# A change to a kernel

A Trainium2 kernel in Tile for eight cores. Each change is traced through the code before it is run; then its result is given, and at the end why.

## The inputs

From the reference program:

~~~python
kernel_name = 'mk_seq_preln_d1_jaxref_r8_46ca5b'
~~~

The reference program's inputs, by name, type and shape, before any split over the cores:

~~~text
L0_attn_x: bfloat16 [8, 512, 128]
L0_attn_Wk: bfloat16 [128, 128]
L0_attn_bk: bfloat16 [128]
L0_attn_Wv: bfloat16 [128, 512]
L0_attn_bv: bfloat16 [512]
L0_attn_Wf: bfloat16 [512, 128]
L0_attn_bf: bfloat16 [128]
L0_ffn_w_q: bfloat16 [128, 512]
L0_ffn_w_k: bfloat16 [128, 512]
L0_ffn_w_gate: bfloat16 [128, 64]
L0_ffn_value_experts: bfloat16 [8, 8, 128, 64]
L0_ffn_output_experts: bfloat16 [8, 8, 64, 128]
~~~

## The kernel

This version passes the check below.

~~~python
from concourse import mybir
F32 = mybir.dt.float32
BF = mybir.dt.bfloat16
HF = mybir.dt.float16
ALU = mybir.AluOpType
ACT = mybir.ActivationFunctionType
AX = mybir.AxisListType
def input_shard_spec():
    return {"L0_attn_x": (("core_a", "core_b", "hbm"), None, None)}
def kernel(tc, ins, outs):
    nc = tc.nc
    out = outs[0]
    x_d = ins["L0_attn_x"]
    NT = 4
    gdram = nc.dram_tensor("gate_rows", [NT, 64, 128], BF)
    from contextlib import ExitStack
    with ExitStack() as es:
        cst = es.enter_context(tc.sbuf_pool(name="cst", bufs=1))
        per = es.enter_context(tc.sbuf_pool(name="per", bufs=1))
        gp = es.enter_context(tc.sbuf_pool(name="gp", bufs=2))
        g1p = es.enter_context(tc.sbuf_pool(name="g1p", bufs=1))
        wk = es.enter_context(tc.sbuf_pool(name="wk", bufs=2))
        pp = es.enter_context(tc.sbuf_pool(name="pp", bufs=6))
        ps_sc = es.enter_context(tc.psum_pool(name="ps_sc", bufs=2))
        ps_a2 = es.enter_context(tc.psum_pool(name="ps_a2", bufs=2))
        ps_one = es.enter_context(tc.psum_pool(name="ps_one", bufs=1))
        ps_py = es.enter_context(tc.psum_pool(name="ps_py", bufs=2))
        xb = cst.tile([128, NT, 128], BF, name="xb")
        nc.sync.dma_start(out=xb[:, 0, :], in_=x_d[0, 0:128, :])
        Wk = cst.tile([128, 128], BF, name="Wk")
        nc.scalar.dma_start(out=Wk[:], in_=ins["L0_attn_Wk"][:, :])
        Wv = cst.tile([128, 512], BF, name="Wv")
        nc.sync.dma_start(out=Wv[:], in_=ins["L0_attn_Wv"][:, :])
        bias = cst.tile([128, 768], BF, name="bias")
        nc.vector.memset(bias[:], 0.0)
        nc.scalar.dma_start(out=bias[0:1, 0:128], in_=ins["L0_attn_bk"][:].unsqueeze(0))
        nc.scalar.dma_start(out=bias[0:1, 128:640], in_=ins["L0_attn_bv"][:].unsqueeze(0))
        nc.scalar.dma_start(out=bias[0:1, 640:768], in_=ins["L0_attn_bf"][:].unsqueeze(0))
        nc.sync.dma_start(out=xb[:, 1:NT, :], in_=x_d[0, 128:512, :].rearrange("(t p) d -> p t d", p=128))
        e0 = cst.tile([128, 128], BF, name="e0")
        nc.vector.memset(e0[:], 0.0)
        nc.vector.memset(e0[0:1, :], 1.0)
        Wf = cst.tile([128, 4, 128], BF, name="Wf")
        nc.sync.dma_start(out=Wf[:], in_=ins["L0_attn_Wf"][:, :].rearrange("(c p) d -> p c d", p=128))
        Wf32 = cst.tile([128, 4, 128], F32, name="Wf32")
        Wg = cst.tile([128, 64], BF, name="Wg")
        nc.sync.dma_start(out=Wg[:], in_=ins["L0_ffn_w_gate"][:, :])
        Wq2 = cst.tile([128, 512], BF, name="Wq2")
        nc.sync.dma_start(out=Wq2[:], in_=ins["L0_ffn_w_q"][:, :])
        Wk2 = cst.tile([128, 512], BF, name="Wk2")
        nc.sync.dma_start(out=Wk2[:], in_=ins["L0_ffn_w_k"][:, :])
        VE = cst.tile([128, 8, 8, 64], BF, name="VE")
        for e in range(8):
            nc.sync.dma_start(out=VE[:, :, e, :], in_=ins["L0_ffn_value_experts"][e, :, :, :].rearrange("h d k -> d h k"))
        OE = cst.tile([128, 4, 8, 128], BF, name="OE")
        for h in range(8):
            nc.sync.dma_start(
                out=OE[64 * (h % 2) : 64 * (h % 2) + 64, h // 2, :, :],
                in_=ins["L0_ffn_output_experts"][:, h, :, :].rearrange("e k d -> k e d"),
            )
        ones_f = cst.tile([128, 128], F32, name="ones_f")
        nc.vector.memset(ones_f[:], 1.0)
        id_f = cst.tile([128, 128], F32, name="id_f")
        nc.gpsimd.affine_select(
            out=id_f[:], in_=ones_f[:], pattern=[[-1, 128]], compare_op=ALU.is_equal, fill=0.0, base=0, channel_multiplier=1
        )
        id_h = cst.tile([128, 128], HF, name="id_h")
        nc.vector.tensor_copy(id_h[:], id_f[:])
        id_b = cst.tile([128, 128], BF, name="id_b")
        nc.vector.tensor_copy(id_b[:], id_f[:])
        neg4 = cst.tile([128, 4, 128], BF, name="neg4")
        nc.vector.memset(neg4[:].rearrange("p a q -> p (a q)"), 0.0)
        nc.gpsimd.affine_select(
            out=neg4[:], in_=neg4[:], pattern=[[0, 4], [1, 128]], compare_op=ALU.is_ge, fill=-1e30, base=0, channel_multiplier=-1
        )
        mhalf = cst.tile([128, NT], F32, name="mhalf")
        nc.vector.memset(mhalf[:], -0.5)
        QM = [per.tile([128, 4, 4, 128], HF, name=f"QM{t}") for t in range(NT)]
        qM2 = [per.tile([128, 4, 2, 128], BF, name=f"qM2_{t}") for t in range(NT)]
        nc.vector.memset(QM[0][:].rearrange("p s j q -> p (s j q)").bitcast(F32), 0.0)
        KT = per.tile([128, NT, 4, 128], HF, name='KT')
        Qx = [per.tile([128, 16, 4, 8], HF, name=f"Qx{t}") for t in range(NT)]
        Kx = [per.tile([128, 16, 4, 8], HF, name=f"Kx{t}") for t in range(NT)]
        Vh = [per.tile([128, 16, 33], BF, name=f"Vh{t}") for t in range(NT)]
        Vl = [per.tile([128, 16, 32], BF, name=f"Vl{t}") for t in range(NT)]
        V2 = [per.tile([128, 8, 65], BF, name=f"V2_{t}") for t in range(NT)]
        def zero_pads(t):
            if t > 0:
                nc.gpsimd.memset(QM[t][:].rearrange("p s j q -> p (s j q)").bitcast(F32), 0.0)
            nc.gpsimd.memset(qM2[t][:].rearrange("p c j q -> p (c j q)").bitcast(F32), 0.0)
        def pads(t):
            nc.gpsimd.memset(Qx[t][:, :, 3, :], 0.0)
            nc.gpsimd.memset(Kx[t][:, :, 3, :], 0.0)
            nc.gpsimd.memset(Vh[t][:, :, 32:33], 1.0)
            nc.gpsimd.memset(V2[t][:, :, 64:65], 1.0)
        pads(0)
        kT2 = [per.tile([128, 4, 128], BF, name=f"kT2_{t}") for t in range(NT)]
        x2T_ = [per.tile([128, 2, 128], HF, name=f"x2T{t}") for t in range(NT)]
        gm_ = [per.tile([128, 8, 8], BF, name=f"gm{t}") for t in range(NT)]
        gmB = [None] * NT
        xx1 = [per.tile([128, 128], F32, name=f"xx1_{t}") for t in range(NT)]
        xn = [per.tile([128, 128], F32, name=f"xn{t}") for t in range(NT)]
        own = [per.tile([128, 128], BF, name=f"own{t}") for t in range(NT)]
        every = [per.tile([128, 8, 128], BF, name=f"every{t}") for t in range(NT)]
        def rstd_of(var, n, tag):
            ve = wk.tile([128, n], F32, name=f"ve_{tag}", tag=f"ve_{tag}")
            nc.vector.tensor_scalar(ve[:], var, 1e-5, None, op0=ALU.add)
            r = wk.tile([128, n], F32, name=f"r_{tag}", tag=f"r_{tag}")
            nc.gpsimd.tensor_tensor(r[:], ve[:], mhalf[:, 0:n], op=ALU.pow)
            return r
        mv1 = per.tile([128, NT, 2], F32, name="mv1")
        def ln1(ts):
            for t in ts:
                st = wk.tile([128, 6], F32, name="st", tag="st")
                nc.vector.bn_stats(st[:], xb[:, t, :])
                nc.vector.bn_aggr(mv1[:, t, :], st[:])
            return rstd_of(mv1[:, ts[0] : ts[-1] + 1, 1], len(ts), f"ln1{ts[0]}")
        def prologue(t, r1):
            x1 = wk.tile([128, 128], F32, name="x1", tag="x1")
            nc.vector.tensor_scalar(x1[:], xb[:, t, :], mv1[:, t, 0:1], r1, op0=ALU.subtract, op1=ALU.mult)
            nc.gpsimd.tensor_tensor(xx1[t][:], x1[:], xb[:, t, :], op=ALU.add)
            qx = Qx[t][:]
            xs = wk.tile([128, 2, 128], HF, name="xs", tag="xs")
            nc.vector.tensor_copy(xs[:, 0, :], x1[:])
            nc.vector.tensor_tensor(xs[:, 1, :], x1[:], xs[:, 0, :], op=ALU.subtract)
            xhv = xs[:, 0, :].rearrange("p (h d) -> p h d", d=8)
            cp = nc.vector.tensor_copy if t == 0 else nc.gpsimd.tensor_copy
            cp(qx[:, :, 0:2, :], xhv.unsqueeze(2).to_broadcast([128, 16, 2, 8]))
            cp(qx[:, :, 2, :], xs[:, 1, :].rearrange("p (h d) -> p h d", d=8))
            pt = ps_py.tile([128, 2, 128], HF, name="pt", tag="py")
            nc.tensor.transpose(pt[:, 0, :], xs[:, 0, :], id_h[:])
            nc.tensor.transpose(pt[:, 1, :], xs[:, 1, :], id_h[:])
            x1T = wk.tile([128, 2, 128], HF, name="x1T", tag="x1T")
            nc.scalar.copy(x1T[:], pt[:])
            pk = ps_py.tile([128, 128], F32, name="pk", tag="py")
            nc.tensor.matmul(pk[:], x1T[:, 0, :], Wk[:], start=True, stop=False)
            nc.tensor.matmul(pk[:], x1T[:, 1, :], Wk[:], start=False, stop=False)
            nc.tensor.matmul(pk[:], e0[:], bias[:, 0:128], start=False, stop=True)
            kx = Kx[t][:]
            pkv = pk[:].rearrange("p (h d) -> p h d", d=8)
            nc.vector.tensor_copy(kx[:, :, 0:4:2, :], pkv.unsqueeze(2).to_broadcast([128, 16, 2, 8]))
            nc.vector.tensor_tensor(kx[:, :, 1, :], pkv, kx[:, :, 0, :], op=ALU.subtract)
            qs = qx.rearrange("p (s j) a d -> p s (j a d)", s=4)
            ks = kx.rearrange("p (s j) a d -> p s (j a d)", s=4)
            pq = ps_py.tile([128, 4, 128], HF, name="pq", tag="py")
            for s in range(4):
                nc.tensor.transpose(pq[:, s, :], qs[:, s, :], id_h[:])
            if t == 0:
                for j in range(4):
                    (nc.scalar.copy if j % 2 else nc.vector.tensor_copy)(QM[t][32 * j : 32 * j + 32, :, j, :], pq[32 * j : 32 * j + 32, :, :])
            else:
                QT = wk.tile([128, 4, 128], HF, name="QT", tag="QT")
                nc.scalar.copy(QT[:], pq[:])
                for j in range(4):
                    nc.sync.dma_start(out=QM[t][32 * j : 32 * j + 32, :, j, :], in_=QT[32 * j : 32 * j + 32, :, :])
            pk2 = ps_py.tile([128, 4, 128], HF, name="pk2", tag="py")
            for s in range(4):
                nc.tensor.transpose(pk2[:, s, :], ks[:, s, :], id_h[:])
            nc.vector.tensor_copy(KT[:, t, :, :], pk2[:])
            pv = ps_py.tile([128, 512], F32, name="pv", tag="py")
            nc.tensor.matmul(pv[:], x1T[:, 0, :], Wv[:], start=True, stop=False)
            nc.tensor.matmul(pv[:], x1T[:, 1, :], Wv[:], start=False, stop=False)
            nc.tensor.matmul(pv[:], e0[:], bias[:, 128:640], start=False, stop=True)
            pvv = pv[:].rearrange("p (h d) -> p h d", d=32)
            nc.scalar.copy(Vh[t][:, :, 0:32], pvv)
            nc.vector.tensor_tensor(Vl[t][:], pvv, Vh[t][:, :, 0:32], op=ALU.subtract)
        cnt = [0]
        def attn1(t, o1):
            kbs = [t] + list(range(t))
            for u in range(2):
                acc = ps_one.tile([128, 8, 33], F32, name="acc", tag="acc1")
                for i, kb in enumerate(kbs):
                    for ss in range(2):
                        st_ = 2 * u + ss
                        sc = ps_sc.tile([128, 4, 128], F32, name="sc", tag="sc")
                        nc.tensor.matmul(sc[:], KT[:, kb, st_, :], QM[t][:, st_, :, :], start=True, stop=kb != t)
                        if kb == t:
                            nc.tensor.matmul(sc[:], id_b[:], neg4[:], start=False, stop=True)
                        p = pp.tile([128, 4, 128], F32, name="p", tag="p")
                        nc.scalar.activation(p[:], sc[:], ACT.Exp)
                        hi = p[:].bitcast(BF).rearrange("p h (q two) -> p h q two", two=2)[:, :, :, 1]
                        lo = pp.tile([128, 4, 128], BF, name="lo", tag="lo")
                        cnt[0] += 1
                        eng = nc.gpsimd if cnt[0] % 5 in (1, 3) else nc.vector
                        eng.tensor_tensor(lo[:], p[:], hi, op=ALU.subtract)
                        for j in range(4):
                            h = 4 * st_ + j
                            a = 4 * ss + j
                            first = i == 0 and a == 0
                            last = i == len(kbs) - 1
                            nc.tensor.matmul(acc[:, a, :], hi[:, j, :], Vh[kb][:, h, :], start=first, stop=False, skip_group_check=True)
                            nc.tensor.matmul(acc[:, a, 0:32], hi[:, j, :], Vl[kb][:, h, :], start=False, stop=False, skip_group_check=True)
                            nc.tensor.matmul(acc[:, a, :], lo[:, j, :], Vh[kb][:, h, :], start=False, stop=last, skip_group_check=True)
                rs = wk.tile([128, 8], F32, name="rs", tag="rs")
                nc.vector.reciprocal(rs[:], acc[:, :, 32])
                nc.vector.tensor_tensor(
                    o1[:, 8 * u : 8 * u + 8, :],
                    acc[:, :, 0:32],
                    rs[:].unsqueeze(2).to_broadcast([128, 8, 32]),
                    op=ALU.mult,
                )
        def gelu(o1, n):
            g = g1p.tile([128, n, 4, 128], F32, name="g", tag=f"g{n}")
            nc.scalar.activation(g[:].rearrange("p t c n -> p (t c n)"), o1.rearrange("p t h d -> p (t h d)"), ACT.Gelu)
            return g
        def post1(t, g):
            pg = ps_one.tile([128, 4, 128], F32, name="pg", tag="mm")
            for c in range(4):
                nc.tensor.transpose(pg[:, c, :], g[:, c, :], id_f[:])
            gT = wk.tile([128, 4, 128], F32, name="gT", tag="gT")
            nc.scalar.copy(gT[:], pg[:])
            pw = ps_one.tile([128, 128], F32, name="pw", tag="mm")
            nc.tensor.matmul(pw[:], e0[:], bias[:, 640:768], start=True, stop=False)
            for c in range(4):
                nc.tensor.matmul(pw[:], gT[:, c, :], Wf32[:, c, :], start=False, stop=c == 3)
            nc.vector.tensor_tensor(xn[t][:], pw[:], xx1[t][:], op=ALU.add)
        def gates(t):
            st = wk.tile([128, 6], F32, name="st2", tag="st")
            nc.vector.bn_stats(st[:], xn[t][:])
            mv = wk.tile([128, 2], F32, name="mv2", tag="mv2")
            nc.vector.bn_aggr(mv[:], st[:])
            r = rstd_of(mv[:, 1:2], 1, "ln2")
            x2 = wk.tile([128, 128], F32, name="x2", tag="x2")
            nc.vector.tensor_scalar(x2[:], xn[t][:], mv[:, 0:1], r[:], op0=ALU.subtract, op1=ALU.mult)
            x2s = wk.tile([128, 2, 128], HF, name="x2s", tag="x2s")
            nc.vector.tensor_copy(x2s[:, 0, :], x2[:])
            nc.vector.tensor_tensor(x2s[:, 1, :], x2[:], x2s[:, 0, :], op=ALU.subtract)
            pt = ps_one.tile([128, 2, 128], HF, name="pt2", tag="mm")
            nc.tensor.transpose(pt[:, 0, :], x2s[:, 0, :], id_h[:])
            nc.tensor.transpose(pt[:, 1, :], x2s[:, 1, :], id_h[:])
            x2T = x2T_[t]
            nc.vector.tensor_copy(x2T[:], pt[:])
            pl = ps_one.tile([128, 8, 8], F32, name="pl", tag="mm")
            plf = pl[:].rearrange("p h e -> p (h e)")
            nc.tensor.matmul(plf, x2T[:, 0, :], Wg[:], start=True, stop=False)
            nc.tensor.matmul(plf, x2T[:, 1, :], Wg[:], start=False, stop=True)
            lmax = wk.tile([128, 8], F32, name="lmax", tag="lmax")
            nc.vector.tensor_reduce(lmax[:], pl[:], axis=AX.X, op=ALU.max)
            oh = wk.tile([128, 8, 8], F32, name="oh", tag="oh")
            nc.vector.tensor_tensor(oh[:], pl[:], lmax[:].unsqueeze(2).to_broadcast([128, 8, 8]), op=ALU.is_equal)
            th = wk.tile([128, 8], F32, name="th", tag="th")
            nc.scalar.activation(th[:], lmax[:], ACT.Tanh, scale=0.5)
            gt = wk.tile([128, 8], F32, name="gt", tag="gt")
            nc.vector.tensor_scalar(gt[:], th[:], 0.5, 0.5, op0=ALU.mult, op1=ALU.add)
            gm = gm_[t]
            nc.vector.tensor_tensor(gm[:], oh[:], gt[:].unsqueeze(2).to_broadcast([128, 8, 8]), op=ALU.mult)
            pgm = ps_one.tile([64, 128], BF, name="pgm", tag="mm")
            nc.tensor.transpose(pgm[:], gm[:].rearrange("p h e -> p (h e)"), id_b[:])
            gmT = wk.tile([64, 128], BF, name="gmT", tag="gmT")
            nc.vector.tensor_copy(gmT[:], pgm[:])
            nc.sync.dma_start(out=gdram[t, :, :], in_=gmT[:])
            gmB[t] = gp.tile([128, 4, 8, 128], BF, name=f"gmB{t}", tag="gmB")
            for h2 in range(2):
                src = gdram[t, :, :].rearrange("(hp two e) n -> two hp (e n)", two=2, e=8)[h2, :, :]
                nc.sync.dma_start(
                    out=gmB[t][64 * h2 : 64 * h2 + 64, :, :, :].rearrange("p hp e n -> p hp (e n)"), in_=src.partition_broadcast(64)
                )
        def values(t):
            x2T = x2T_[t]
            gm = gm_[t]
            for W in (Wq2, Wk2):
                pq = ps_py.tile([128, 4, 128], F32, name="pq2", tag="py")
                for c in range(4):
                    nc.tensor.matmul(pq[:, c, :], W[:, 128 * c : 128 * c + 128], x2T[:, 0, :], start=True, stop=True)
                if W is Wk2:
                    nc.scalar.copy(kT2[t][:], pq[:])
                else:
                    nc.scalar.copy(qM2[t][0:64, :, 0, :], pq[0:64, :, :])
                    nc.vector.tensor_copy(qM2[t][64:128, :, 1, :], pq[64:128, :, :])
            va = ps_a2.tile([128, 8, 64], F32, name="va", tag="acc2")
            for hg in range(2):
                G = wk.tile([128, 4, 64, 8], BF, name="G", tag="G")
                Y = wk.tile([128, 2, 64, 8], BF, name="Y", tag="Y")
                for hh in range(4):
                    h = 4 * hg + hh
                    py = ps_py.tile([128, 64, 8], F32, name="py", tag="py")
                    nc.tensor.matmul(py[:], x2T[:, 0, :], VE[:, h, :, :].rearrange("p e k -> p k e"), start=True, stop=True)
                    if hh < 2:
                        nc.vector.tensor_tensor(G[:, hh, :, :], py[:], gm[:, h, :].unsqueeze(1).to_broadcast([128, 64, 8]), op=ALU.mult)
                    else:
                        nc.scalar.copy(Y[:, hh - 2, :, :], py[:])
                        nc.vector.tensor_tensor(
                            G[:, hh, :, :], Y[:, hh - 2, :, :], gm[:, h, :].unsqueeze(1).to_broadcast([128, 64, 8]), op=ALU.mult
                        )
                for e in range(8):
                    nc.tensor.matmul(
                        va[:, 4 * hg : 4 * hg + 4, :], id_b[:], G[:, :, :, e], start=hg == 0 and e == 0, stop=e == 7, skip_group_check=True
                    )
            nc.scalar.copy(V2[t][:, :, 0:64], va[:])
        def attn2(t, o2):
            kbs = list(range(t + 1))
            for u in range(2):
                acc = ps_a2.tile([128, 4, 65], F32, name="acc2", tag="acc2")
                for i, kb in enumerate(kbs):
                    sc = ps_sc.tile([128, 4, 128], F32, name="sc2", tag="sc")
                    for cc_ in range(2):
                        c = 2 * u + cc_
                        nc.tensor.matmul(sc[:, 2 * cc_ : 2 * cc_ + 2, :], kT2[kb][:, c, :], qM2[t][:, c, :, :], start=cc_ == 0, stop=kb != t, skip_group_check=True)
                    if kb == t:
                        nc.tensor.matmul(sc[:], id_b[:], neg4[:], start=False, stop=True, skip_group_check=True)
                    p = pp.tile([128, 4, 128], BF, name="p2", tag="p2")
                    nc.scalar.activation(p[:], sc[:], ACT.Exp, scale=0.125)
                    for c in range(4):
                        nc.tensor.matmul(
                            acc[:, c, :], p[:, c, :], V2[kb][:, 4 * u + c, :], start=i == 0 and c == 0, stop=i == len(kbs) - 1,
                            skip_group_check=True,
                        )
                rs = wk.tile([128, 4], F32, name="rs2", tag="rs2")
                nc.vector.reciprocal(rs[:], acc[:, :, 64])
                nc.vector.tensor_tensor(
                    o2[:, 4 * u : 4 * u + 4, :], acc[:, :, 0:64], rs[:].unsqueeze(2).to_broadcast([128, 4, 64]),
                    op=ALU.mult,
                )
        def out2(t, o2):
            po = ps_one.tile([128, 4, 128], BF, name="po", tag="mm")
            for hp in range(4):
                nc.tensor.transpose(po[:, hp, :], o2[:, 2 * hp : 2 * hp + 2, :].rearrange("p a k -> p (a k)"), id_b[:])
            og = wk.tile([128, 4, 8, 128], BF, name="og", tag="og")
            pf = ps_a2.tile([128, 128], F32, name="pf", tag="acc2")
            for hp in range(4):
                nc.vector.tensor_tensor(
                    og[:, hp, :, :], po[:, hp, :].unsqueeze(1).to_broadcast([128, 8, 128]), gmB[t][:, hp, :, :], op=ALU.mult
                )
                for e in range(8):
                    nc.tensor.matmul(pf[:], og[:, hp, e, :], OE[:, hp, e, :], start=hp == 0 and e == 0, stop=hp == 3 and e == 7)
            nc.vector.tensor_tensor(own[t][:], pf[:], xn[t][:], op=ALU.add)
        def send(t):
            with tc.collective(replica_groups=[list(range(8))], shared_outs=[every[t][:]], sems=1) as cc:
                (recv,) = cc.sems
                cc.remote_dma_broadcast_einops(every[t][:], own[t][:], remote_sem=recv, repeat="R p f -> S p R f")
                cc.wait_inc(recv, 16, acquire=[every[t][:]])
            nc.sync.dma_start(out=out[:, 128 * t : 128 * t + 128, :].rearrange("r p d -> p r d"), in_=every[t][:])
        o1 = per.tile([128, NT, 16, 32], F32, name="o1")
        o2 = [per.tile([128, 8, 64], BF, name=f"o2_{t}") for t in range(NT)]
        warm = ps_a2.tile([128, 512], F32, name="warm", tag="acc2")
        for i in range(12):
            nc.tensor.matmul(warm[:], id_b[:], neg4[:].rearrange("p a q -> p (a q)"), start=True, stop=True)
        ra = ln1([0])
        prologue(0, ra[:, 0:1])
        attn1(0, o1[:, 0, :, :])
        rb = ln1([1, 2, 3])
        pads(1)
        zero_pads(1)
        prologue(1, rb[:, 0:1])
        attn1(1, o1[:, 1, :, :])
        nc.vector.tensor_copy(Wf32[:], Wf[:])
        pads(2)
        zero_pads(0)
        zero_pads(2)
        g = gelu(o1[:, 0:2, :, :], 2)
        prologue(2, rb[:, 1:2])
        pads(3)
        zero_pads(3)
        for t in range(2):
            post1(t, g[:, t, :, :])
            gates(t)
        attn1(2, o1[:, 2, :, :])
        prologue(3, rb[:, 2:3])
        g = gelu(o1[:, 2:3, :, :], 1)
        post1(2, g[:, 0, :, :])
        gates(2)
        attn1(3, o1[:, 3, :, :])
        g = gelu(o1[:, 3:4, :, :], 1)
        post1(3, g[:, 0, :, :])
        gates(3)
        for t in range(NT):
            values(t)
            attn2(t, o2[t])
            out2(t, o2[t])
            send(t)
~~~

## The check

Each version is built for the chip and then run in the instruction-level simulator with its race detector on. The run must end, and the outputs must be finite and agree with the reference within bounds. A version can fail by a data race, a semaphore race, a deadlock, NaN or inf, wrong values, a read of memory that it has not written, or a refusal by the build. The simulator fills memory that was never written with NaN and refuses most reads of bytes that still belong to an earlier tile. Tile gives a tile its slot at its first write; tiles of one tag take their slots in the order in which the code first writes them, while other ready work may be reordered; a deadlock over slots is found when the kernel is built.

## Change 1, to the kernel above

~~~diff
--- before.py
+++ after.py
@@ -12,7 +12,7 @@
     out = outs[0]
     x_d = ins["L0_attn_x"]
     NT = 4
-    gdram = nc.dram_tensor("gate_rows", [NT, 64, 128], BF)
+    gdram = [nc.dram_tensor(f"gate_rows{t}", [64, 128], BF) for t in range(NT)]
     from contextlib import ExitStack
     with ExitStack() as es:
         cst = es.enter_context(tc.sbuf_pool(name="cst", bufs=1))
@@ -21,8 +21,8 @@
         g1p = es.enter_context(tc.sbuf_pool(name="g1p", bufs=1))
         wk = es.enter_context(tc.sbuf_pool(name="wk", bufs=2))
         pp = es.enter_context(tc.sbuf_pool(name="pp", bufs=6))
-        ps_sc = es.enter_context(tc.psum_pool(name="ps_sc", bufs=2))
-        ps_a2 = es.enter_context(tc.psum_pool(name="ps_a2", bufs=2))
+        ps_sc = es.enter_context(tc.psum_pool(name="ps_sc", bufs=3))
+        gx = es.enter_context(tc.sbuf_pool(name="gx", bufs=3))
         ps_one = es.enter_context(tc.psum_pool(name="ps_one", bufs=1))
         ps_py = es.enter_context(tc.psum_pool(name="ps_py", bufs=2))
         xb = cst.tile([128, NT, 128], BF, name="xb")
@@ -98,6 +98,7 @@
         x2T_ = [per.tile([128, 2, 128], HF, name=f"x2T{t}") for t in range(NT)]
         gm_ = [per.tile([128, 8, 8], BF, name=f"gm{t}") for t in range(NT)]
         gmB = [None] * NT
+        gmX = [[] for _ in range(NT)]
         xx1 = [per.tile([128, 128], F32, name=f"xx1_{t}") for t in range(NT)]
         xn = [per.tile([128, 128], F32, name=f"xn{t}") for t in range(NT)]
         own = [per.tile([128, 128], BF, name=f"own{t}") for t in range(NT)]
@@ -165,39 +166,49 @@
             nc.scalar.copy(Vh[t][:, :, 0:32], pvv)
             nc.vector.tensor_tensor(Vl[t][:], pvv, Vh[t][:, :, 0:32], op=ALU.subtract)
         cnt = [0]
-        def attn1(t, o1):
+        def attn1_units(t):
             kbs = [t] + list(range(t))
+            out_ = []
             for u in range(2):
-                acc = ps_one.tile([128, 8, 33], F32, name="acc", tag="acc1")
+                st = {}
                 for i, kb in enumerate(kbs):
                     for ss in range(2):
-                        st_ = 2 * u + ss
-                        sc = ps_sc.tile([128, 4, 128], F32, name="sc", tag="sc")
-                        nc.tensor.matmul(sc[:], KT[:, kb, st_, :], QM[t][:, st_, :, :], start=True, stop=kb != t)
-                        if kb == t:
-                            nc.tensor.matmul(sc[:], id_b[:], neg4[:], start=False, stop=True)
-                        p = pp.tile([128, 4, 128], F32, name="p", tag="p")
-                        nc.scalar.activation(p[:], sc[:], ACT.Exp)
-                        hi = p[:].bitcast(BF).rearrange("p h (q two) -> p h q two", two=2)[:, :, :, 1]
-                        lo = pp.tile([128, 4, 128], BF, name="lo", tag="lo")
-                        cnt[0] += 1
-                        eng = nc.gpsimd if cnt[0] % 5 in (1, 3) else nc.vector
-                        eng.tensor_tensor(lo[:], p[:], hi, op=ALU.subtract)
-                        for j in range(4):
-                            h = 4 * st_ + j
-                            a = 4 * ss + j
-                            first = i == 0 and a == 0
-                            last = i == len(kbs) - 1
-                            nc.tensor.matmul(acc[:, a, :], hi[:, j, :], Vh[kb][:, h, :], start=first, stop=False, skip_group_check=True)
-                            nc.tensor.matmul(acc[:, a, 0:32], hi[:, j, :], Vl[kb][:, h, :], start=False, stop=False, skip_group_check=True)
-                            nc.tensor.matmul(acc[:, a, :], lo[:, j, :], Vh[kb][:, h, :], start=False, stop=last, skip_group_check=True)
+                        out_.append((t, u, st, kb, 2 * u + ss, ss, i == 0 and ss == 0, i == len(kbs) - 1, i == len(kbs) - 1 and ss == 1))
+            return out_
+        P = {}
+        def sc_exp(n, unit):
+            t, u, st, kb, s_, ss, first, lastkb, fin = unit
+            sc = ps_sc.tile([128, 4, 128], F32, name="sc", tag="sc")
+            nc.tensor.matmul(sc[:], KT[:, kb, s_, :], QM[t][:, s_, :, :], start=True, stop=kb != t)
+            if kb == t:
+                nc.tensor.matmul(sc[:], id_b[:], neg4[:], start=False, stop=True)
+            p = pp.tile([128, 4, 128], F32, name="p", tag="p")
+            nc.scalar.activation(p[:], sc[:], ACT.Exp)
+            hi = p[:].bitcast(BF).rearrange("p h (q two) -> p h q two", two=2)[:, :, :, 1]
+            lo = pp.tile([128, 4, 128], BF, name="lo", tag="lo")
+            eng = nc.gpsimd if n % 5 in (1, 3) else nc.vector
+            eng.tensor_tensor(lo[:], p[:], hi, op=ALU.subtract)
+            P[n] = (hi, lo)
+        def pv_unit(n, unit):
+            t, u, st, kb, s_, ss, first, lastkb, fin = unit
+            hi, lo = P.pop(n)
+            if first:
+                st["acc"] = ps_one.tile([128, 8, 33], F32, name="acc", tag="acc1")
+            acc = st["acc"]
+            for j in range(4):
+                h = 4 * s_ + j
+                a = 4 * ss + j
+                nc.tensor.matmul(acc[:, a, :], hi[:, j, :], Vh[kb][:, h, :], start=first and j == 0, stop=False, skip_group_check=True)
+                nc.tensor.matmul(acc[:, a, 0:32], hi[:, j, :], Vl[kb][:, h, :], start=False, stop=False, skip_group_check=True)
+            for j in range(4):
+                h = 4 * s_ + j
+                a = 4 * ss + j
+                nc.tensor.matmul(acc[:, a, :], lo[:, j, :], Vh[kb][:, h, :], start=False, stop=lastkb, skip_group_check=True)
+            if fin:
                 rs = wk.tile([128, 8], F32, name="rs", tag="rs")
                 nc.vector.reciprocal(rs[:], acc[:, :, 32])
                 nc.vector.tensor_tensor(
-                    o1[:, 8 * u : 8 * u + 8, :],
-                    acc[:, :, 0:32],
-                    rs[:].unsqueeze(2).to_broadcast([128, 8, 32]),
-                    op=ALU.mult,
+                    o1[:, t, 8 * u : 8 * u + 8, :], acc[:, :, 0:32], rs[:].unsqueeze(2).to_broadcast([128, 8, 32]), op=ALU.mult
                 )
         def gelu(o1, n):
             g = g1p.tile([128, n, 4, 128], F32, name="g", tag=f"g{n}")
@@ -248,16 +259,22 @@
             nc.tensor.transpose(pgm[:], gm[:].rearrange("p h e -> p (h e)"), id_b[:])
             gmT = wk.tile([64, 128], BF, name="gmT", tag="gmT")
             nc.vector.tensor_copy(gmT[:], pgm[:])
-            nc.sync.dma_start(out=gdram[t, :, :], in_=gmT[:])
+            nc.sync.dma_start(out=gdram[t][:, :], in_=gmT[:])
+            for hf in range(2):
+                gX = gx.tile([128, 4, 8, 128], BF, name="gX", tag="gX")
+                nc.sync.dma_start(
+                    out=gX[:].rearrange("p h e n -> p (h e n)"),
+                    in_=gdram[t][32 * hf : 32 * hf + 32, :].rearrange("r n -> (r n)").partition_broadcast(128),
+                )
+                gmX[t].append(gX)
             gmB[t] = gp.tile([128, 4, 8, 128], BF, name=f"gmB{t}", tag="gmB")
             for h2 in range(2):
-                src = gdram[t, :, :].rearrange("(hp two e) n -> two hp (e n)", two=2, e=8)[h2, :, :]
+                src = gdram[t][:, :].rearrange("(hp two e) n -> two hp (e n)", two=2, e=8)[h2, :, :]
                 nc.sync.dma_start(
                     out=gmB[t][64 * h2 : 64 * h2 + 64, :, :, :].rearrange("p hp e n -> p hp (e n)"), in_=src.partition_broadcast(64)
                 )
         def values(t):
             x2T = x2T_[t]
-            gm = gm_[t]
             for W in (Wq2, Wk2):
                 pq = ps_py.tile([128, 4, 128], F32, name="pq2", tag="py")
                 for c in range(4):
@@ -267,63 +284,76 @@
                 else:
                     nc.scalar.copy(qM2[t][0:64, :, 0, :], pq[0:64, :, :])
                     nc.vector.tensor_copy(qM2[t][64:128, :, 1, :], pq[64:128, :, :])
-            va = ps_a2.tile([128, 8, 64], F32, name="va", tag="acc2")
-            for hg in range(2):
-                G = wk.tile([128, 4, 64, 8], BF, name="G", tag="G")
-                Y = wk.tile([128, 2, 64, 8], BF, name="Y", tag="Y")
-                for hh in range(4):
-                    h = 4 * hg + hh
-                    py = ps_py.tile([128, 64, 8], F32, name="py", tag="py")
-                    nc.tensor.matmul(py[:], x2T[:, 0, :], VE[:, h, :, :].rearrange("p e k -> p k e"), start=True, stop=True)
-                    if hh < 2:
-                        nc.vector.tensor_tensor(G[:, hh, :, :], py[:], gm[:, h, :].unsqueeze(1).to_broadcast([128, 64, 8]), op=ALU.mult)
-                    else:
-                        nc.scalar.copy(Y[:, hh - 2, :, :], py[:])
-                        nc.vector.tensor_tensor(
-                            G[:, hh, :, :], Y[:, hh - 2, :, :], gm[:, h, :].unsqueeze(1).to_broadcast([128, 64, 8]), op=ALU.mult
+                yield
+            va = ps_py.tile([128, 8, 64], F32, name="va", tag="py")
+            for h in (3, 0, 1, 2, 7, 4, 5, 6):
+                XG = wk.tile([128, 8, 128], HF, name="XG", tag="XGp" if h % 4 == 3 else "XG")
+                eng = nc.gpsimd if h % 4 == 3 else nc.vector
+                eng.tensor_tensor(XG[:], x2T[:, 0, :].unsqueeze(1).to_broadcast([128, 8, 128]), gmX[t][h // 4][:, h % 4, :, :], op=ALU.mult)
+                XGs[t, h] = XG
+                if h % 4 == 3:
+                    continue
+                for hh in (h,) if h % 4 < 2 else (h, h + 1):
+                    for e in range(8):
+                        nc.tensor.matmul(
+                            va[:, hh, :], XGs[t, hh][:, e, :], VE[:, hh, e, :], start=hh == 0 and e == 0, stop=e == 7, skip_group_check=True
                         )
-                for e in range(8):
-                    nc.tensor.matmul(
-                        va[:, 4 * hg : 4 * hg + 4, :], id_b[:], G[:, :, :, e], start=hg == 0 and e == 0, stop=e == 7, skip_group_check=True
-                    )
+                yield
             nc.scalar.copy(V2[t][:, :, 0:64], va[:])
-        def attn2(t, o2):
-            kbs = list(range(t + 1))
-            for u in range(2):
-                acc = ps_a2.tile([128, 4, 65], F32, name="acc2", tag="acc2")
-                for i, kb in enumerate(kbs):
+            yield
+        XGs = {}
+        def attn2(t):
+            units = [(u, kb) for u in range(2) for kb in range(t + 1)]
+            ps = {}
+            acc = None
+            L = 2
+            for n in range(len(units) + L):
+                if n < len(units):
+                    u, kb = units[n]
                     sc = ps_sc.tile([128, 4, 128], F32, name="sc2", tag="sc")
-                    for cc_ in range(2):
-                        c = 2 * u + cc_
-                        nc.tensor.matmul(sc[:, 2 * cc_ : 2 * cc_ + 2, :], kT2[kb][:, c, :], qM2[t][:, c, :, :], start=cc_ == 0, stop=kb != t, skip_group_check=True)
-                    if kb == t:
-                        nc.tensor.matmul(sc[:], id_b[:], neg4[:], start=False, stop=True, skip_group_check=True)
+                    for c_ in range(2):
+                        c = 2 * u + c_
+                        nc.tensor.matmul(sc[:, 2 * c_ : 2 * c_ + 2, :], kT2[kb][:, c, :], qM2[t][:, c, :, :], start=c_ == 0, stop=True, skip_group_check=True)
                     p = pp.tile([128, 4, 128], BF, name="p2", tag="p2")
                     nc.scalar.activation(p[:], sc[:], ACT.Exp, scale=0.125)
+                    if kb == t:
+                        nc.gpsimd.affine_select(
+                            out=p[:], in_=p[:], pattern=[[0, 4], [1, 128]], compare_op=ALU.is_ge, fill=0.0, base=0, channel_multiplier=-1
+                        )
+                    ps[n] = p
+                if n >= L:
+                    u, kb = units[n - L]
+                    p = ps.pop(n - L)
+                    if kb == 0:
+                        acc = ps_one.tile([128, 4, 65], F32, name="acc2", tag="acc2")
                     for c in range(4):
                         nc.tensor.matmul(
-                            acc[:, c, :], p[:, c, :], V2[kb][:, 4 * u + c, :], start=i == 0 and c == 0, stop=i == len(kbs) - 1,
-                            skip_group_check=True,
+                            acc[:, c, :], p[:, c, :], V2[kb][:, 4 * u + c, :], start=kb == 0 and c == 0, stop=kb == t, skip_group_check=True
                         )
-                rs = wk.tile([128, 4], F32, name="rs2", tag="rs2")
-                nc.vector.reciprocal(rs[:], acc[:, :, 64])
-                nc.vector.tensor_tensor(
-                    o2[:, 4 * u : 4 * u + 4, :], acc[:, :, 0:64], rs[:].unsqueeze(2).to_broadcast([128, 4, 64]),
-                    op=ALU.mult,
-                )
-        def out2(t, o2):
-            po = ps_one.tile([128, 4, 128], BF, name="po", tag="mm")
+                    if kb == t:
+                        rs = wk.tile([128, 4], F32, name="rs2", tag="rs2")
+                        nc.vector.reciprocal(rs[:], acc[:, :, 64])
+                        nc.vector.tensor_tensor(
+                            o2[t][:, 4 * u : 4 * u + 4, :], acc[:, :, 0:64], rs[:].unsqueeze(2).to_broadcast([128, 4, 64]), op=ALU.mult
+                        )
+                yield
+        def out2(t):
+            pf = ps_one.tile([128, 128], F32, name="pf", tag="mm")
+            og = wk.tile([128, 4, 8, 128], BF, name="og", tag="og")
+            po = ps_py.tile([128, 4, 128], BF, name="po", tag="py")
             for hp in range(4):
-                nc.tensor.transpose(po[:, hp, :], o2[:, 2 * hp : 2 * hp + 2, :].rearrange("p a k -> p (a k)"), id_b[:])
-            og = wk.tile([128, 4, 8, 128], BF, name="og", tag="og")
-            pf = ps_a2.tile([128, 128], F32, name="pf", tag="acc2")
+                nc.tensor.transpose(po[:, hp, :], o2[t][:, 2 * hp : 2 * hp + 2, :].rearrange("p a k -> p (a k)"), id_b[:])
+            yield
             for hp in range(4):
                 nc.vector.tensor_tensor(
                     og[:, hp, :, :], po[:, hp, :].unsqueeze(1).to_broadcast([128, 8, 128]), gmB[t][:, hp, :, :], op=ALU.mult
                 )
                 for e in range(8):
                     nc.tensor.matmul(pf[:], og[:, hp, e, :], OE[:, hp, e, :], start=hp == 0 and e == 0, stop=hp == 3 and e == 7)
+                yield
             nc.vector.tensor_tensor(own[t][:], pf[:], xn[t][:], op=ALU.add)
+            send(t)
+            yield
         def send(t):
             with tc.collective(replica_groups=[list(range(8))], shared_outs=[every[t][:]], sems=1) as cc:
                 (recv,) = cc.sems
@@ -332,39 +362,53 @@
             nc.sync.dma_start(out=out[:, 128 * t : 128 * t + 128, :].rearrange("r p d -> p r d"), in_=every[t][:])
         o1 = per.tile([128, NT, 16, 32], F32, name="o1")
         o2 = [per.tile([128, 8, 64], BF, name=f"o2_{t}") for t in range(NT)]
-        warm = ps_a2.tile([128, 512], F32, name="warm", tag="acc2")
-        for i in range(12):
-            nc.tensor.matmul(warm[:], id_b[:], neg4[:].rearrange("p a q -> p (a q)"), start=True, stop=True)
+        units = [x for t in range(NT) for x in attn1_units(t)]
+        L = 2
+        def stage2(ts):
+            for t in ts:
+                yield from values(t)
+                yield from attn2(t)
+                yield from out2(t)
+        fill = stage2(range(NT))
+        state = {}
+        def at(n):
+            if n == 0:
+                state["rb"] = ln1([1, 2, 3])
+                pads(1)
+                zero_pads(1)
+                prologue(1, state["rb"][:, 0:1])
+            if n == 4:
+                nc.gpsimd.tensor_copy(Wf32[:], Wf[:])
+                pads(2)
+                zero_pads(2)
+                prologue(2, state["rb"][:, 1:2])
+            if n == 8:
+                pads(3)
+                zero_pads(0)
+                zero_pads(3)
+                prologue(3, state["rb"][:, 2:3])
+            if n == 13:
+                g = gelu(o1[:, 0:2, :, :], 2)
+                for t in range(2):
+                    post1(t, g[:, t, :, :])
+                    gates(t)
+            if n == 25:
+                g = gelu(o1[:, 2:3, :, :], 1)
+                post1(2, g[:, 0, :, :])
+                gates(2)
+            if n == 41:
+                g = gelu(o1[:, 3:4, :, :], 1)
+                post1(3, g[:, 0, :, :])
+                gates(3)
+            if n >= 20:
+                next(fill, None)
         ra = ln1([0])
         prologue(0, ra[:, 0:1])
-        attn1(0, o1[:, 0, :, :])
-        rb = ln1([1, 2, 3])
-        pads(1)
-        zero_pads(1)
-        prologue(1, rb[:, 0:1])
-        attn1(1, o1[:, 1, :, :])
-        nc.vector.tensor_copy(Wf32[:], Wf[:])
-        pads(2)
-        zero_pads(0)
-        zero_pads(2)
-        g = gelu(o1[:, 0:2, :, :], 2)
-        prologue(2, rb[:, 1:2])
-        pads(3)
-        zero_pads(3)
-        for t in range(2):
-            post1(t, g[:, t, :, :])
-            gates(t)
-        attn1(2, o1[:, 2, :, :])
-        prologue(3, rb[:, 2:3])
-        g = gelu(o1[:, 2:3, :, :], 1)
-        post1(2, g[:, 0, :, :])
-        gates(2)
-        attn1(3, o1[:, 3, :, :])
-        g = gelu(o1[:, 3:4, :, :], 1)
-        post1(3, g[:, 0, :, :])
-        gates(3)
-        for t in range(NT):
-            values(t)
-            attn2(t, o2[t])
-            out2(t, o2[t])
-            send(t)
+        for n in range(len(units) + L):
+            if n < len(units):
+                sc_exp(n, units[n])
+            if n >= L:
+                pv_unit(n - L, units[n - L])
+            at(n)
+        for _ in fill:
+            pass
~~~

### Trace

1. Hunks in order.
 - `gdram` becomes four DRAM tensors of [64, 128].
 - `ps_sc` goes from 2 to 3 slots, `ps_a2` disappears, and SBUF pool `gx` with 3 slots appears.
 - `gmX` is a list of lists.
 - `attn1` is split into `attn1_units`, `sc_exp` and `pv_unit`, the last two keyed by `P[n]`.
 - `gates` adds two broadcast DMAs into `gX`.
 - `values`, `attn2` and `out2` become generators. `va` and `po` move to tag "py", `acc2` gets its own tag in `ps_one`, and `pf` moves to "mm".
 - `G` and `Y` go; `XG` and `XGp` come.
 - The mask in `attn2` becomes an `affine_select`.
 - The driver becomes a loop over n with `at(n)`; the warm matmuls go.

2. PSUM banks. `ps_sc` has one tag with 3 slots. `ps_one` has acc1, mm and acc2, one each. `ps_py` has 2. The sum is 3+3+2 = 8 banks. Each tile is at most 2 KiB: `va` is 8·64·4 = 2048 bytes and `acc2` is 4·65·4 = 1040. The eight banks suffice.

3. Unit indices. Tile t gives 2·(t+1)·2 units: 4, 8, 12, 16, in total 40, so n runs 0 to 41. `pv_unit` reaches unit 11 at n=13, unit 23 at n=25 and unit 39 at n=41, each just before `at(n)` calls `gelu` for those tiles. Prologues 1, 2, 3 come at n=0, 4, 8, before their first units 4, 12, 24. `zero_pads(0)` at n=8 precedes the first `values(0)` at n=20. Each read follows its writer.

4. Accumulation in `pv_unit`. At n=2, j=0 has `start=first and j == 0`, which clears the bank's bits. The other heads then overwrite on clear bits, and the `Vl` and `lo` matmuls add. For ss=1, `first` is false and columns 4..7 still have clear bits. The single start per bank is the idiom the Trainium skill's PSUM page gives for groups sharing a bank. The same holds for `va` with `hh == 0 and e == 0`, since heads 0, 1, 2, 3 are issued with 0 first, and for `acc2` with `kb == 0 and c == 0`.

5. Arithmetic of `values`. Row r of `gdram[t]` is 8h+e, so rows 32·hf onward hold heads 4hf to 4hf+3, flat as (h e n), matching `gX`. `XG[d,e,n] = x2T[d,n]·g[n,h,e]`. Matmul with `VE[:, hh, e, :]` summed over e gives the selected value. Head 3's `XGs` is written on gpsimd before heads (2, 3) consume it; head 7 likewise. All `XG` operands are in SBUF, so gpsimd may take them.

6. Masking in `attn2`. The keys are on partitions and q is on the free axis; base 0, multiplier -1 and pattern [1,128] keep q ≥ key, as `neg4` did. Fill 0.0 replaces whatever `Exp` gave. `p` is in SBUF, so gpsimd never touches PSUM. With L=2, unit n-2 is popped after it was stored, and the loop runs to len+2.

7. Could slots lock? `gX` order is (0,0),(0,1),(1,0),(1,1),(2,0),(2,1), and so on, over 3 slots. (1,1) needs (0,0) released by heads 0..3 of `values(0)`, which needs only tile 0's gates. (2,1) needs (1,0), released by `values(1)`, which needs (1,1). (3,1) needs (2,0), released by `values(2)`. Every arrow points to an earlier t. `gmB` needs `out2(t-2)`, also earlier.

8. Could "mm" lock through `pf`? Yields per tile are 9 for `values`, 2(t+1)+2 for `attn2` and 6 for `out2`: 19 for t=0. The fill starts at n=20, so `out2(0)` spans n=33 to 38, between the gates calls at 25 and 41. At n=39..41 only `values(1)` begins. Later `out2` calls follow all gates. No "mm" tile is interleaved with an open `pf`, so no cycle.

9. "py" and "sc". After n=8 the only users of "py" are the fill's own tiles: `va` takes one slot until its copy to `V2`, while `pq2` tiles end earlier. `sc2` tiles sit among `sc` tiles, but their inputs `kT2`, `qM2` depend on gates(0) only while attention 1 is live. No ring closes.

10. SBUF space: `gx` adds 3·4·8·128·2 = 24,576 bytes per partition while `G` and `Y` (2·6,144) give way to `XG` and `XGp` (2·4,096). All pools are open together under `es`, so the total can be formed, with 32-byte padding.
 - cst: VE 8,192, OE 8,192, Wf32 2,048, bias 1,536; xb, Wv, Wf, Wq2, Wk2, neg4 6·1,024; ones_f and id_f 1,024; Wk, e0, id_h, id_b 1,024; Wg 128; mhalf 32. Sum 28,320.
 - per: QM 16,384, qM2 8,192, KT 4,096, Qx 4,096, Kx 4,096, Vh 4,224, Vl 4,096, V2 4,224, kT2 4,096, x2T 2,048, gm 512, xx1 2,048, xn 2,048, own 1,024, every 8,192, mv1 32, o1 8,192, o2 4,096. Sum 81,696.
 - gp 2·8,192 = 16,384; g1p 4,096+2,048 = 6,144.
 - wk per slot: og 8,192, XG 2,048, XGp 2,048, gT 2,048, QT 1,024, five of 512 (x1, xs, x1T, x2, x2s) 2,560, oh 256, gmT 256, thirteen small ones 416. Sum 18,848; twice 37,696.
 - pp 6·(2,048+1,024+1,024) = 24,576.
 - gx 24,576.

11. The total is 28,320+81,696+16,384+6,144+37,696+24,576+24,576 = 219,392 bytes. The Trainium skill's SBUF page gives 224 KiB active less 16 KiB of DMA descriptor scratch, about 208 KiB = 212,992 bytes. The sum is 6,400 above that. Before the change it was 219,392 - 24,576 - 8,192 + 12,288 = 198,912, which fits. The gap exceeds any padding slack in the sum. If the builder withheld no scratch, 229,376 bytes would hold it; the printed lines do not show that.

12. Weighing. Order, indices, PSUM bits and slot chains close. The only place left open is space: `gx` with `bufs=3` pushes the live pools past the usable partition, on every schedule and at build time. The forecast is a refusal for space, tempered by the chance that the full 224 KiB is available; in that case the riskiest access would be `gX` (1,1), closed by the `values(0)` readers needing nothing later.

Verdict before the run: the build refuses it (chance of passing: 40 in 100).

### Result

The version was refused by the build.

~~~text
ValueError: Not enough space for pool "gx" with 24 kb per partition, max_allocated=0 in MemoryType.SB. There was 17.59375 kb per partition left
Pool allocated at kernel.py:33
~~~

## Trying a fix

Steps 10 to 12 found this space fault. The message gives `gx` 24 kb with 17.59375 kb left, so 6.40625 kb is missing. One 8 kb `gX` slot exceeds that. Cutting `bufs=3` to 2 keeps every precomputed gate broadcast and only delays its reuse.

~~~diff
--- before.py
+++ after.py
@@ -23,5 +23,5 @@
         pp = es.enter_context(tc.sbuf_pool(name="pp", bufs=6))
         ps_sc = es.enter_context(tc.psum_pool(name="ps_sc", bufs=3))
-        gx = es.enter_context(tc.sbuf_pool(name="gx", bufs=3))
+        gx = es.enter_context(tc.sbuf_pool(name="gx", bufs=2))
         ps_one = es.enter_context(tc.psum_pool(name="ps_one", bufs=1))
         ps_py = es.enter_context(tc.psum_pool(name="ps_py", bufs=2))
~~~

The pool now asks for 16 kb and leaves 1.59375 kb. The new risk is a slot cycle: both halves of tile t now wait for the readers in `values(t-1)`. Those readers need only earlier `gX` tiles, and `gmB` for the earlier tile is loaded before the waiting DMA. No cycle follows. A fault in the rewritten stages that the refusal hid remains possible. Chance of passing: 80 in 100.

The patched version passed the check.

The run confirms that `gx` fits with two slots and that no slot cycle or fault in the rewritten stages stood behind the refusal; the patched version was not run on a chip. The patch cures the fault. It gives up the third slot, so `gX` (1,0) now waits for the readers of (0,0) instead of loading beside tile 0's halves. A smaller `og`, made per `hp`, is another place with enough bytes.

## Why change 1 failed

In this kernel a pool takes its slots times the sum of its tags, and pools open together must fit one partition. The size of `gX` comes from the code, the room left from the message. Before the change there was no `gx`, and the pools came to 198,912 bytes. Dropping `G` and `Y` for `XG` and `XGp` freed only 4,096 bytes in `wk`, far less than the new pool asks.

On a chip. The build refuses this version, so no program exists and nothing reaches a chip.

The trace in hindsight. The forecast was right, by the right cause. Steps 10 and 11 decided it: the sum of the pools, 219,392 bytes with `gx`, recounts exactly.

Step 11 subtracts correctly in "The sum is 6,400 above that", but the real shortage is 6,560 bytes. The trace took "about 208 KiB" as 212,992, while the other pools' 194,816 bytes and the 18,016 left imply a limit of 212,832. What holds the other 160 bytes is not printed.

The result settles the open doubt of steps 11 and 12: the full 229,376 bytes are not available. The refusal left steps 2 to 9 untested. The patched version keeps all their lines but the slot count of `gx`, and passes. Step 7's argument also holds with two slots: each `gX` tile then waits for the readers of the same half of tile t-1, which is still an earlier t.

To carry over. When a change adds or enlarges an SBUF pool beside pools that stay open, add up every tag times its slots in bytes and compare with the roughly 208 KiB usable per partition, not the 224 KiB active.
